# A change to a kernel

A Trainium2 kernel in raw Bass. Each change is traced through the code before it is run; then its result is given, and at the end why.

## The inputs

From the reference program:

~~~python
kernel_name = 'mk_gnn_ffn_d4_gnn_r64_41c606'
~~~

The reference program's inputs, by name, type and shape:

~~~text
x: float32 [128, 512]
src: int32 [2048]
dst: int32 [2048]
edge_weight: float32 [2048]
L0_gnn_emb_1: float32 [512, 128]
L0_gnn_emb_2: float32 [512, 128]
L0_gnn_alpha_p: float32 [1]
L0_gnn_beta_p: float32 [1]
L0_ffn_Wg: float32 [512, 8]
L0_ffn_W1: float32 [8, 512, 1024]
L0_ffn_b1: float32 [8, 1024]
L0_ffn_W2: float32 [8, 1024, 512]
L0_ffn_b2: float32 [8, 512]
L1_gnn_eps: float32 []
L1_gnn_W1: float32 [512, 512]
L1_gnn_b1: float32 [512]
L1_gnn_W2: float32 [512, 512]
L1_gnn_b2: float32 [512]
L1_gnn_gamma: float32 [512]
L1_gnn_beta: float32 [512]
L1_ffn_Wr: float32 [512, 8]
L1_ffn_br: float32 [8]
L1_ffn_W1: float32 [8, 512, 32]
L1_ffn_b1: float32 [8, 32]
L1_ffn_W2: float32 [8, 32, 512]
L1_ffn_b2: float32 [8, 512]
L2_gnn_gate_W: float32 [512, 4]
L2_gnn_gate_b: float32 [4]
L2_gnn_Wl: float32 [4, 2, 512, 512]
L2_gnn_bl: float32 [4, 2, 512]
L2_gnn_Wr: float32 [4, 2, 512, 512]
L2_ffn_rw: float32 [7, 512]
L2_ffn_rb: float32 [7]
L2_ffn_w1: float32 [8, 512, 2048]
L2_ffn_b1: float32 [8, 2048]
L2_ffn_w2: float32 [8, 2048, 512]
L2_ffn_b2: float32 [8, 512]
L3_gnn_Wq: float32 [512, 512]
L3_gnn_Wk: float32 [512, 512]
L3_gnn_Wv: float32 [512, 512]
L3_gnn_Wo: float32 [512, 512]
L3_gnn_ln1_g: float32 [512]
L3_gnn_ln1_b: float32 [512]
L3_gnn_ln2_g: float32 [512]
L3_gnn_ln2_b: float32 [512]
L3_gnn_W1: float32 [512, 32]
L3_gnn_b1: float32 [32]
L3_gnn_W2: float32 [32, 512]
L3_gnn_b2: float32 [512]
L3_ffn_gate_w: float32 [8, 512]
L3_ffn_w1: float32 [8, 1024, 512]
L3_ffn_w2: float32 [8, 512, 1024]
L3_ffn_sg_gate: float32 [1024, 512]
L3_ffn_sg_up: float32 [1024, 512]
L3_ffn_sg_down: float32 [512, 1024]
~~~

## The kernel

This version passes the check below. Parts that the changes do not touch are left out, as marked.

~~~python
from contextlib import ExitStack
import concourse.bass as bass
from concourse import mybir
P = 128
D = 512
KC = D // P
NE = 2048
EC = NE // P
RAW_SLOTS = 8
SPLIT_SLOTS = 4
WIDE_SLOTS = 4
BRIDGE = {"l0g": 0, "l0f": 11, "l1g": 9, "l1f": 35, "l2g": 20, "l2f": 23, "l3g": 11, "l3f": 3}
# ... lines 13 to 20 left out
DK = D // HEADS
# ... lines 22 to 56 left out
COL_HALVES = [slice(0, D // 2), slice(D // 2, D)]
# ... lines 58 to 81 left out
def gnn_ffn_kernel(nc, A, out):
    with ExitStack() as ctx:
        def sb(name, shape, dt=F32):
            return ctx.enter_context(nc.sbuf_tensor(name, shape, dt))
# ... lines 86 to 88 left out
        def sm(name):
            if name not in named:
                named[name] = ctx.enter_context(nc.semaphore("s_" + name))
            return named[name]
# ... lines 93 to 96 left out
        XN = sb("XN", [P, D])
        XT = sb("XT", [P, KC, P])
# ... lines 99 to 108 left out
        affine = sb("affine", [P, 4, D])
        side = sb("side", [P, KC, 256])
        b2 = sb("b2", [33, D])
        brow = sb("brow", [65, D])
        ones = sb("ones", [65, P])
        sel_all = sb("sel_all", [P, E8, P], F32R)
        iota_t = sb("iota_t", [P, P])
        ident = sb("ident", [P, P])
# ... lines 117 to 122 left out
        mat_a = sb("mat_a", [P, P])
# ... lines 124 to 126 left out
        ends = sb("ends", [P, 2, EC])
        st_halves = sb("st_halves", [P, 15])
        wg0 = sb("wg0", [P, KC, E8])
        wr1 = sb("wr1", [P, KC, E8])
        wg2 = sb("wg2", [P, KC, E4])
# ... lines 132 to 138 stand in the diff
        gates = sb("gates", [P, 16])
        gT = sb("gT", [E8, P])
        row = sb("row", [P, 8, E8])
        st = sb("st", [P, 9])
        mv = sb("mv", [P, 2])
        rstd = sb("rstd", [P, 2])
# ... lines 145 to 152 left out
        weight_hot = affine[:].rearrange("p c n -> p (c n)").rearrange("p (k n) -> p k n", n=P)
        diag = agg1
        mat_1 = c_ds
        mat_3 = mat_a
# ... lines 157 to 162 left out
        pre = [bank("pre0"), bank("pre1")]
        tp = bank("tp")
        y = [bank("y0"), bank("y1")]
        wt = [bank("wt0"), bank("wt1")]
        ms = bank("ms")
# ... lines 168 to 182 left out
        def wait_rounded(engine, g, quarters=4, it=None):
            engine.wait_ge(w_hi_ready, at(4 * g + quarters, 32, it))
        def wait_split(engine, g, quarters=4, it=None):
# ... lines 186 to 191 left out
        def wide_loads(queue, name):
            for s in range(WIDE_SLOTS):
                e, part = divmod(s, 2 if name[:2] == "L0" else 4)
                queue.dma_start(bias_wide[:, s], A[name][e, part * D:(part + 1) * D].partition_broadcast(P)).then_inc(
# ... lines 196 to 198 left out
        def _(sp):
            sp.dma_start(ends_i[:].rearrange("p n k -> p (n k)"), A["edges"]).then_inc(sm("edges_in"), 16)
            sp.dma_start(side[:], A["L0_gnn_emb"]).then_inc(sm("emb_in"), 16)
            sp.dma_start(scal[:], A["scalars"].partition_broadcast(P)).then_inc(sm("scal_in"), 16)
            def small(dst, src, sem):
                sp.dma_start(dst, src).then_inc(sm(sem), 16)
            def early_loads(g):
                if g == 3:
                    wide_loads(sp, "L0_ffn_b1")
                    for e in range(WIDE_SLOTS // 2, E8):
                        small(l0_bias_row(e), A["L0_ffn_b1"][e:e + 1, :], "l0_bias_in")
                    for top in (0, E8):
                        small(l2g_raw[top:top + E8, :], A["L2_gnn_bl"].rearrange("e l n -> (e l) n"), "bl_in")
                    small(wg0[:], A["L0_ffn_Wg"], "wg0_in")
                if g == 5:
                    small(b2[0:E8, :], A["L0_ffn_b2"], "b2_l0")
# ... lines 215 to 217 left out
                if g == RAW_SLOTS:
                    small(wr1[:], A["L1_ffn_Wr"], "routers_in")
                    small(wg2[:], A["L2_gnn_gate_W"], "routers_in")
                    small(rwT[:, 0, :, 0:7], A["L2_ffn_rw"], "routers_in")
                    small(rwT[:, 1], A["L3_ffn_gate_w"], "routers_in")
                    small(rbias[:, 0, :], A["L1_ffn_br"].partition_broadcast(P), "rbias_in")
                    small(rbias[:, 1, 0:E4], A["L2_gnn_gate_b"].partition_broadcast(P), "rbias_in")
                    small(rbias[:, 2, 0:7], A["L2_ffn_rb"].partition_broadcast(P), "rbias_in")
                    for i, name in enumerate(("L1_gnn_b1", "L1_gnn_b2")):
                        small(brow[32 * i:32 * i + 1, :], A[name].rearrange("(a n) -> a n", a=1), "brow_in")
                    small(brow[64:65, 0:E8 * H1], A["L1_ffn_b1"].rearrange("(a e) n -> a (e n)", a=1), "brow_in")
# ... lines 229 to 236 stand in the diff
            def load(g, it=None):
                if it is None and g <= RAW_SLOTS + 2:
                    early_loads(g)
                if g >= RAW_SLOTS or it is not None:
                    wait_split(sp, g - RAW_SLOTS, 4, it)
                sp.dma_start(raw[:, g % RAW_SLOTS].rearrange("p c n -> p (c n)"),
                             A["chunks"][at(g, RAW_SLOTS, it)]).then_inc(landed[g % RAW_SLOTS], 16)
# ... lines 244 to 249 left out
            for g in range((2 + turns) * RAW_SLOTS, CHUNKS):
                if g == G_L3G:
                    sp.wait_ge(widened, L2F.widened + L2F.n - WIDE_SLOTS)
                    for i, name in enumerate(("L3_gnn_ln1_g", "L3_gnn_ln1_b", "L3_gnn_ln2_g", "L3_gnn_ln2_b")):
                        small(affine[:, i], A[name].partition_broadcast(P), "affine_l3")
                    sp.wait_ge(sm("seed"), nth("seed", "l2f"))
                    small(b2[0:32, :], A["L3_gnn_W2"], "l3_small_in")
# ... lines 257 to 259 left out
            sp.dma_start(out[:, COL_HALVES[0]], X[:, COL_HALVES[0]]).then_inc(sm("out_written"), 16)
            sp.wait_ge(y_summed, L3F.summed + L3F.n // 2)
            sp.dma_start(out[:, COL_HALVES[1]], X[:, COL_HALVES[1]]).then_inc(sm("out_written"), 16)
            sp.wait_ge(sm("out_written"), 32)
        @block.gpsimd
        def _(pool):
            n = [0]
            def link(ins):
                n[0] += 1
                ins.then_inc(sm("pool_link"), 1)
                pool.wait_ge(sm("pool_link"), n[0])
            link(pool.memset(ident[:], 0.0))
            link(pool.affine_select(out=ident[:], in_=ident[:], compare_op=ALU.not_equal, fill=1.0, base=0,
# ... lines 273 to 277 left out
            def inv_std(tag):
                pool.wait_ge(sm("var"), nth("var", tag))
                pool.tensor_tensor(rstd[:, 1:2], mv[:, 1:2], mhalf[:], ALU.pow).then_inc(sm("rstd"), 1)
            inv_std("l0g")
            pool.wait_ge(sm("src_ready"), EC)
            link(pool.memset(tri[:], 1.0))
# ... lines 284 to 290 stand in the diff
            pool.affine_select(out=half[:, 1:2], in_=half[:, 1:2], compare_op=ALU.is_gt, fill=-1.0, base=8,
                               pattern=[[0, 1]], channel_multiplier=-1).then_inc(sm("half"), 1)
            def widen(pipe, s):
                e, part = divmod(s, pipe.U if pipe.U == 4 else 2)
                bias_row = l0_bias_row(e) if pipe is L0F else l2_bias_row(e)
# ... lines 296 to 301 left out
            for tag in NORMED[1:]:
                inv_std(tag)
                pipe = {"l0f": L0F, "l2f": L2F}.get(tag)
                if pipe is not None:
# ... lines 306 to 309 left out
                    pool.wait_ge(sm("rstd"), nth("rstd", tag))
# ... lines 311 to 315 left out
        def _(act):
            def small(dst, src, sem):
                act.dma_start(dst, src).then_inc(sm(sem), 16)
            small(X[:], A["x"], "x_in")
            def round_chunk(g, it=None):
# ... lines 321 to 325 left out
                act.activation(w_hi[:, g % SPLIT_SLOTS], raw[:, g % RAW_SLOTS], ACT.Copy).then_inc(w_hi_ready, 4)
            def round_half(g, first):
# ... lines 328 to 331 left out
                act.activation(w_hi[:, g % SPLIT_SLOTS, part], raw[:, g % RAW_SLOTS, part], ACT.Copy).then_inc(
# ... lines 333 to 336 left out
            def plain_x(tag, ready):
                for part in range(2):
                    act.wait_ge(sm(ready), half_of(ready, tag, part))
                    copy_turned(part, XT).then_inc(sm("xt32"), 1)
# ... lines 341 to 346 left out
            def round_turned(ready, bank_ap, dst, done):
                act.wait_ge(sm(ready), 1)
                act.activation(dst, bank_ap[:].rearrange("p (c n) -> p c n", n=P), ACT.Copy).then_inc(sm(done), 1)
# ... lines 350 to 353 left out
            def pipeline(pipe, after0):
# ... lines 355 to 374 left out
                def activate(s, it=None):
                    act.wait_ge(chunk_done, at(pipe.chunk(s) + 1, 8, it))
                    if pipe.lead == 0:
                        act.activation(h[:, s % 2], pre[s % 2][:], pipe.act).then_inc(h_ready, 1)
                    else:
                        if s == 0:
                            act.wait_ge(sm("rstd"), nth("rstd", pipe.tag))
                        act.activation(h[:, s % 2], pre[s % 2][:], pipe.act, scale=rstd[:, 1:2]).then_inc(
                            sm("gate_ready") if s < pipe.lead else h_ready, 1)
                def high_turned(s, it=None):
                    act.wait_ge(h_turned, at(pipe.turned + s, 4, it))
                    act.activation(hT_hi[:, (s - 1) % 2], tp[:].rearrange("p (c n) -> p c n", n=P),
                                   ACT.Copy).then_inc(hT_hi_ready, 1)
# ... lines 388 to 399 left out
            def seed_bias(pipe, s, it=None):
# ... lines 401 to 406 left out
                act.activation(pre[s % 2][:], bias_wide[:, s % WIDE_SLOTS], ACT.Copy).then_inc(bias_seeded, 1)
            def weigh_hots(ks):
                for k in ks:
                    act.wait_ge(sm("dst_ready"), k + 1)
                    act.activation(weight_hot[:, k], dst_hot[:, k], ACT.Copy, scale=edge_weight[:, k:k + 1]).then_inc(
# ... lines 412 to 418 left out
            for i, scale in enumerate((-1.0, 1.0)):
                act.wait_ge(sm("l0g_x12"), i + 1)
                act.activation(h[:, 0, i * P:(i + 1) * P], pre[i][:, 0:P], ACT.Copy, scale=scale).then_inc(
# ... lines 422 to 429 left out
            act.activation(w_hi[:, 0, 0:2], raw[:, 0, 0:2], ACT.Copy).then_inc(w_hi_ready, 2)
            act.wait_ge(sm("l0g_vT"), 1)
            act.activation(h[:, 1, 0:P], ms[:, 0:P], ACT.Copy).then_inc(sm("l0g_vTs"), 1)
            act.activation(w_hi[:, 0, 2:4], raw[:, 0, 2:4], ACT.Copy).then_inc(w_hi_ready, 2)
# ... lines 434 to 439 left out
            act.activation(c_sd[:], y[1][:, 0:P], ACT.Copy).then_inc(sm("c_sd"), 1)
# ... lines 441 to 449 left out
            act.activation(bias_hl[0:16, :], l2g_raw, ACT.Copy).then_inc(sm("bias_hi"), 1)
            act.activation(l2g_raw, l2g_raw, ACT.Copy, scale=half[:, 0:1]).then_inc(sm("bias_hi"), 1)
            for e in range(WIDE_SLOTS // 4, 4):
                small(l2_bias_row(e), A["L2_ffn_b1"][e:e + 1, :], "l2_bias_in")
            small(b2[0:E8, :], A["L1_ffn_b2"], "b2_l1")
            round_x("l1g", False)
            for part, cols in enumerate(COL_HALVES):
# ... lines 457 to 460 left out
                act.activation(h[:, 0, cols], (y[1], pre[0])[part][:, 0:D // 2], ACT.Relu).then_inc(sm("l1g_h"), 1)
# ... lines 462 to 464 left out
            round_chunk(G_L1G + 3)
            plain_x("l1f", "xt")
            act.wait_ge(sm("l1f_hT"), 1)
            act.activation(h[:, 1, 0:2 * P], tp[:, 0:2 * P], ACT.Copy).then_inc(sm("l1f_hTs"), 1)
            act.activation(iota_t[:], c_ds[:], ACT.Relu, scale=-1.0, bias=1.0).then_inc(sm("unlinked"), 1)
# ... lines 470 to 475 stand in the diff
            small_done = sm("l1f_done")
            act.wait_ge(small_done, 2)
            for e in range(4, E8):
                small(l2_bias_row(e), A["L2_ffn_b1"][e:e + 1, :], "l2_bias_in")
            small(b2[0:E8, :], A["L2_ffn_b2"], "b2_l2")
            round_x("l2g", True)
            round_turned("l2g_xagg", y[0], aggT_hi[:, 0], "l2g_xagghi")
            def round_agg(s):
                act.wait_ge(sm("l2g_agg"), s)
                act.activation(aggT_hi[:, agg_slot(s - 1)], wt[0][:].rearrange("p (c n) -> p c n", n=P),
                               ACT.Copy).then_inc(sm("l2g_agg_hi"), 1)
            g = G_L2G
            for s in range(E4 + 2):
                if s < E4:
# ... lines 490 to 492 left out
                    act.activation(h[:, s % 2], pre[s % 2][:], ACT.Relu).then_inc(sm("l2g_h"), 1)
# ... lines 494 to 496 left out
                if 1 <= s <= E4:
                    act.wait_ge(sm("l2g_turned"), s)
                    act.activation(hT_hi[:, (s - 1) % 2], tp[:].rearrange("p (c n) -> p c n", n=P), ACT.Copy).then_inc(
# ... lines 500 to 502 left out
                if s >= 2:
# ... lines 504 to 508 left out
                    if s == E4 + 1:
                        for part, cols in enumerate(COL_HALVES):
# ... lines 511 to 514 left out
                            act.activation(weighted[:, s % 2 * D + cols.start:s % 2 * D + cols.stop],
                                           (y[s % 2], ms)[part][:, 0:D // 2], ACT.Relu, scale=gates[:, s - 2:s - 1]).then_inc(
# ... lines 517 to 540 left out
            act.activation(h[:, 0], pre[0][:], ACT.Copy, scale=row[:, 7, 5:6]).then_inc(sm("l3g_q"), 1)
            act.wait_ge(chunk_done, G_L3G + 2)
            for cols in COL_HALVES:
                act.activation(h[:, 1, cols], pre[1][:, cols], ACT.Copy, scale=rstd[:, 1:2]).then_inc(sm("l3g_k"), 1)
            act.wait_ge(sm("l3g_qT"), 1)
            act.activation(scratch[:, 2 * D:3 * D], tp[:], ACT.Copy).then_inc(sm("l3g_qTs"), 1)
# ... lines 547 to 554 left out
            act.activation(values[:, :, 0:DK], y[0][:].rearrange("p (h d) -> p h d", d=DK), ACT.Copy,
                           scale=rstd[:, 1:2]).then_inc(
                sm("l3g_v"), 1)
            exp_half(1)
            round_half(G_L3F, 2)
            round_halves("l3g_aT", hT_hi[:, 0], "l3g_aThi")
            round_half(G_L3F + 1, 0)
            round_half(G_L3F + 1, 2)
            round_half(G_L3F + 2, 0)
# ... lines 564 to 570 stand in the diff
            pipeline(L3F, lambda: exp_logits("l3f", E8))
        @block.tensor
        def _(pe):
            def product(g, dst, xs_hi, xs_lo, start, stop, it=None, seeded=False, low=None, high=None, between=None):
                hi, lo = w_hi[:, g % SPLIT_SLOTS], w_lo[:, g % SPLIT_SLOTS]
# ... lines 576 to 578 left out
                for i, (xs, ws, k) in enumerate(passes):
# ... lines 580 to 587 left out
                    last = pe.matmul(dst, xs[:, k], ws[:, k], start=start and i == 0,
                                     stop=stop and i == len(passes) - 1, skip_group_check=seeded)
                last.then_inc(chunk_done, 1)
            def product_halves(g, dsts, xs_hi, xs_lo, start, stop, low, first_done=None, high=None, between=None):
# ... lines 592 to 595 left out
                for part, cols in enumerate(COL_HALVES):
                    for i, (xs, ws, k) in enumerate(passes):
# ... lines 598 to 605 left out
                        last = pe.matmul(dsts[part][:, 0:D // 2], xs[:, k], ws[:, k, cols], start=start and i == 0,
                                         stop=stop and i == len(passes) - 1)
                    if part == 0 and first_done is not None:
                        last.then_inc(first_done, 1)
                last.then_inc(chunk_done, 1)
            def turn(dst, src, done, n=KC):
                for c in range(n):
                    last = pe.transpose(dst[:, c * P:(c + 1) * P], src[:, c * P:(c + 1) * P], ident[:])
                last.then_inc(done, 1)
            def turn_half(src, part, done):
                for c in range(2):
                    col = (2 * part + c) * P
                    last = pe.transpose(turned[part][:, c * P:(c + 1) * P], src[:, col:col + P], ident[:])
                last.then_inc(done, 1)
            def keep_clock(n):
                for _ in range(n):
                    pe.transpose(wt[1][:, 0:P], ident[:], ident[:])
# ... lines 623 to 627 left out
            def logits(tag, w, E):
                for c in range(KC):
                    if c % 2 == 0:
                        pe.wait_ge(sm("xt32"), half_of("xt32", tag, c // 2))
                    last = pe.matmul(ms[:, 0:E], XT[:, c], w[:, c, 0:E], start=c == 0, stop=c == KC - 1)
                last.then_inc(sm("logits"), 1)
            def turn_gates(tag, n):
                pe.wait_ge(sm("gates"), nth("gates", tag))
                pe.transpose(ms[0:n, 0:P], gates[:, 0:n], ident[:]).then_inc(sm("gT"), 1)
# ... lines 637 to 639 left out
            def pipeline(pipe, router, seeded, between=None):
                def step(s, it=None):
# ... lines 642 to 682 left out
                    if s == 3 and seeded:
                        seed(pipe.tag, wt[0][:]).then_inc(sm("seed"), 1)
# ... lines 685 to 710 left out
            for i in range(2):
                for c in range(KC):
                    last = pe.matmul(pre[i][:, 0:P], side[:, c, i * P:(i + 1) * P], XT[:, c],
                                     start=c == 0, stop=c == KC - 1)
                last.then_inc(sm("l0g_x12"), 1)
            weighted_edges(range(3, HOTS_AHEAD))
            pe.wait_ge(sm("l0g_x12s"), 2)
            pe.matmul(ms[:, 0:P], h[:, 0, 0:P], h[:, 0, P:2 * P], start=True, stop=True).then_inc(sm("l0g_sim"), 1)
# ... lines 719 to 726 left out
            pe.transpose(ms[:, 0:P], mat_b[:], ident[:]).then_inc(sm("l0g_vT"), 1)
# ... lines 728 to 730 left out
            pe.matmul(tp[:, 0:P], mat_a[:], v_T, start=True, stop=True).then_inc(sm("l0g_zT"), 1)
            pe.wait_ge(sm("l0g_diag"), 1)
            pe.matmul(wt[1][:, 0:P], v_T, diag[:], start=True, stop=False)
# ... lines 734 to 736 left out
            pe.matmul(wt[1][:, 0:P], agg2[:], mat_1[:], start=False, stop=True).then_inc(sm("l0g_m3"), 1)
# ... lines 738 to 742 left out
            for bank_ap, cols in zip((wt[0], tp), COL_HALVES):
# ... lines 744 to 746 left out
            def graph_matrices(s):
                if s == L0F.n:
                    pe.wait_ge(sm("c_sd"), 1)
                    pe.transpose(ms[:, 0:P], c_sd[:], ident[:]).then_inc(sm("c_dsT"), 1)
            turn_x("l0f")
# ... lines 752 to 758 stand in the diff
            pe.wait_ge(sm("x_left"), 1)
            pe.matmul(y[1][:, 0:D // 2], ones[0:1, :], brow[0:1, COL_HALVES[0]], start=True, stop=False)
            pe.wait_ge(y_summed, L0F.summed + L0F.n // 2)
            pe.matmul(pre[0][:, 0:D // 2], ones[0:1, :], brow[0:1, COL_HALVES[1]], start=True, stop=False)
            pe.wait_ge(sm("agg1"), 1)
            keep_clock(BRIDGE["l1g"])
            for part in range(2):
                pe.wait_ge(sm("xn"), half_of("xn", "l1g", part))
                for c in range(2):
                    col = (2 * part + c) * P
                    last = pe.matmul(turned[part][:, c * P:(c + 1) * P], XN[:, col:col + P], agg1[:], start=True,
                                     stop=True)
                last.then_inc(sm("xt"), 1)
# ... lines 772 to 774 left out
            product_halves(G_L1G, (y[1], pre[0]), x_hi, x_lo, False, True, (sm("xlo"), half_of("xlo", "l1g", 1)),
                           sm("l1g_up_left"), (sm("xhi"), half_of("xhi", "l1g", 0)), lambda: turn_l1g(0))
            def down(part, rows):
# ... lines 778 to 788 left out
                for k in ks:
                    last = pe.matmul(dst, hT_lo[:, 0, k], w_hi[:, i, k, cols], start=False, stop=k == KC - 1)
# ... lines 791 to 801 left out
            for c in range(KC):
                last = pe.matmul(pre[0][:, 0:256], XT[:, c], side[:, c], start=False, stop=c == KC - 1)
            last.then_inc(sm("l1f_pre"), 1)
            pe.wait_ge(sm("agg2_rows"), 1)
            pe.transpose(wt[0][:, 0:P], mat_a[:], ident[:]).then_inc(sm("agg2T"), 1)
# ... lines 807 to 811 left out
            for bank_ap, cols in zip(y, COL_HALVES):
                pe.matmul(bank_ap[:, 0:D // 2], gT[:], b2[0:E8, cols], start=True, stop=False)
            pe.wait_ge(sm("l1f_hTs"), 1)
            pe.wait_ge(sm("l1f_w2"), 16)
            for bank_ap, cols in zip(y, COL_HALVES):
                for c in range(2):
# ... lines 818 to 823 stand in the diff
                last = pe.matmul(y[0][:, c * P:(c + 1) * P], XN[:, c * P:(c + 1) * P], agg2[:], start=True, stop=True)
            last.then_inc(sm("l2g_xagg"), 1)
            g = G_L2G
            pe.wait_ge(sm("bl_split"), 1)
            pe.wait_ge(sm("sel_all"), 1)
            for s in range(E4 + 2):
                if s < E4:
                    pe.matmul(pre[s % 2][:], sel_all[:, 2 * s], bias_hl[:], start=True, stop=False)
                    product(g, pre[s % 2][:], x_hi, x_lo, False, False, low=(sm("xlo"), half_of("xlo", "l2g", 1)),
# ... lines 833 to 835 left out
                    product(g + 1, pre[s % 2][:], aggT_hi[:, 0], aggT_lo[:, 0], False, True, low=(sm("l2g_xagglo"), 1))
# ... lines 837 to 839 left out
                if 1 <= s <= E4:
# ... lines 841 to 846 left out
                    for c in range(KC):
                        last = pe.matmul(wt[0][:, c * P:(c + 1) * P], hs[:, c * P:(c + 1) * P], agg2[:], start=True,
                                         stop=True)
                    last.then_inc(sm("l2g_agg"), 1)
# ... lines 851 to 885 left out
            for part in range(2):
                pe.wait_ge(sm("l3g_k"), part + 1)
                for c in range(2):
                    col = (2 * part + c) * P
                    last = pe.transpose(k_turned[part][:, c * P:(c + 1) * P], h[:, 1, col:col + P], ident[:])
                last.then_inc(sm("l3g_kT"), 1)
            def scores():
                pe.wait_ge(sm("l3g_qTs"), 1)
                for j in range(HEADS // 2):
                    if j % 2 == 0:
                        pe.wait_ge(sm("l3g_kTs"), j // 2 + 1)
                    for p in range(2):
                        rows = slice(p * DK, (p + 1) * DK)
                        last = pe.matmul(scored[p][:, j * P:(j + 1) * P],
                                         scratch[rows, 2 * D + j * P:2 * D + (j + 1) * P],
                                         scratch[rows, 3 * D + j * P:3 * D + (j + 1) * P], start=False, stop=True,
                                         skip_group_check=True)
                last.then_inc(sm("l3g_scores"), 1)
            product(G_L3G + 2, y[0][:], x_hi, x_lo, True, True, between=scores)
            def turn_exps(p):
                pe.wait_ge(sm("l3g_exp"), p + 1)
                for j in range(HEADS // 2):
                    i = 4 * p + j
                    last = pe.transpose((tp, y[1])[p][:, j * P:(j + 1) * P], scratch[:, i * P:(i + 1) * P], ident[:])
                last.then_inc(sm("l3g_pT"), 1)
            probs_T = side[:].rearrange("p c n -> p (c n)")
            def weigh_values(p):
                pe.wait_ge(sm("l3g_pTs"), p + 1)
                for j in range(HEADS // 2):
                    i, hd = 4 * p + j, 2 * j + p
                    last = pe.matmul(pre[p][:, j * (DK + 1):(j + 1) * (DK + 1)], probs_T[:, i * P:(i + 1) * P],
                                     values[:, hd], start=True, stop=True)
                last.then_inc(sm("l3g_av"), 1)
            turn_exps(0)
            keep_clock(6)
# ... lines 921 to 923 left out
            weigh_values(0)
            weigh_values(1)
            keep_clock(6)
            for part in range(2):
                pe.wait_ge(sm("l3g_a"), part + 2)
# ... lines 929 to 944 stand in the diff
            keep_clock(BRIDGE_L3G_OUT[0])
            pe.wait_ge(sm("var"), nth("var", "l3g_out"))
            keep_clock(BRIDGE_L3G_OUT[1])
            pe.wait_ge(sm("var"), nth("var", "l3f"))
            turn_x("l3f")
            pipeline(L3F, lambda: logits("l3f", rwT[:, 1], E8), False)
        @block.vector
        def _(dve):
            n = [0]
            def link(ins):
                n[0] += 1
                ins.then_inc(dve_link, 1)
                dve.wait_ge(dve_link, n[0])
            def chunks4(ap):
                return ap[:].rearrange("p (c n) -> p c n", n=P)
            def statistics(tag, src):
                link(dve.bn_stats(st[:, 0:6], src))
                dve.bn_aggr(mv[:], st[:]).then_inc(sm("var"), 1)
            def var_of_halves(tag):
                dve.bn_aggr(mv[:], st_halves[:]).then_inc(sm("var"), 1)
# ... lines 965 to 970 left out
            def centre_scale(tag, dst, src, gamma):
                dve.wait_ge(sm("var"), nth("var", tag))
                return dve.scalar_tensor_tensor(out=dst, in0=src, scalar=mv[:, 0:1], in1=gamma, op0=ALU.subtract,
                                                op1=ALU.mult)
            def times_rstd_plus(dst, src, add):
                return dve.scalar_tensor_tensor(out=dst, in0=src, scalar=rstd[:, 1:2], in1=add, op0=ALU.mult,
                                                op1=ALU.add)
            def normalise_x(tag):
                dve.wait_ge(sm("rstd"), nth("rstd", tag))
                for cols in COL_HALVES:
                    dve.tensor_scalar(XN[:, cols], X[:, cols], mv[:, 0:1], rstd[:, 1:2], ALU.subtract,
                                      ALU.mult).then_inc(sm("xn"), 1)
            def centre_x(tag):
                dve.wait_ge(sm("var"), nth("var", tag))
                for cols in COL_HALVES:
                    dve.tensor_scalar(XN[:, cols], X[:, cols], mv[:, 0:1], None, ALU.subtract).then_inc(sm("xn"), 1)
# ... lines 987 to 1039 left out
            def negative_max(tag, E):
                link(dve.reduce_max(row[:, 7, 2:3], row[:, 0, 0:E], AX_X))
                dve.tensor_scalar(row[:, 7, 0:1], row[:, 7, 2:3], -1.0, None, ALU.mult).then_inc(sm("max"), 1)
# ... lines 1043 to 1047 left out
            def copy_gates(tag):
                dve.wait_ge(sm("gT"), nth("gT", tag))
                dve.tensor_copy(gT[:], ms[0:E8, 0:P]).then_inc(sm("gTs"), 1)
            def pipeline(pipe, router, per_gate, seeded, between=None, early=None, following=None):
                def step(s, it=None):
# ... lines 1053 to 1065 left out
                    if s < pipe.lead:
                        dve.wait_ge(sm("gate_ready"), s + 1)
                        dve.wait_ge(chunk_done, pipe.chunk(s) + 2)
                        dve.scalar_tensor_tensor(out=h[:, s % 2], in0=y[s % 2][:], scalar=rstd[:, 1:2], in1=h[:, s % 2],
                                                 op0=ALU.mult, op1=ALU.mult).then_inc(sm("shared_ready"), 1)
# ... lines 1071 to 1078 left out
                    if s == 3 and seeded:
                        dve.wait_ge(sm("seed"), nth("seed", pipe.tag))
                        dve.tensor_tensor(X[:], X[:], wt[0][:], ALU.add).then_inc(y_summed, 1)
                    if between is not None and it is None:
                        between(s)
                def add_pair(q, it=None):
                    last = pipe.chunk(2 * q + 3) + (1 if 2 * q + 3 < pipe.n else 0)
                    dve.wait_ge(chunk_done, at(last + 1, 8, it))
# ... lines 1087 to 1089 left out
                    dve.scalar_tensor_tensor(out=X[:], in0=y[q % 2][:], scalar=gate, in1=X[:], op0=ALU.mult,
                                             op1=ALU.add).then_inc(y_summed, 1)
                def last_pair(q):
                    gate = gates[:, q // per_gate:q // per_gate + 1]
                    dve.wait_ge(y_summed, pipe.summed + q)
                    for part, cols in enumerate(COL_HALVES):
# ... lines 1096 to 1099 left out
                        dve.scalar_tensor_tensor(out=X[:, cols], in0=(y[q % 2], pre[0])[part][:, 0:D // 2], scalar=gate,
                                                 in1=X[:, cols], op0=ALU.mult, op1=ALU.add).then_inc(
# ... lines 1102 to 1137 left out
            dve.tensor_reduce(row[:, 0, 0:1], mat_a[:], AX_X, ALU.min).then_inc(sm("min"), 1)
# ... lines 1139 to 1148 left out
            dve.scalar_tensor_tensor(out=mat_b[:], in0=ident[:], scalar=total, in1=mat_a[:],
                                     op0=ALU.mult, op1=ALU.add).then_inc(sm("l0g_v"), 1)
# ... lines 1151 to 1156 left out
            dve.tensor_scalar(mat_a[:], mat_b[:], k_row, None, ALU.mult).then_inc(sm("l0g_a"), 1)
            dve.tensor_scalar(diag[:], ident[:], b_row, None, ALU.mult).then_inc(sm("l0g_diag"), 1)
            dve.wait_ge(sm("l0g_diag"), 1)
            dve.tensor_tensor(mat_1[:], mat_a[:], diag[:], ALU.add).then_inc(sm("l0g_m1"), 1)
# ... lines 1161 to 1167 left out
            dve.scalar_tensor_tensor(out=mat_3[:], in0=wt[1][:, 0:P], scalar=k_row, in1=diag[:], op0=ALU.mult,
                                     op1=ALU.add).then_inc(sm("l0g_m3s"), 1)
# ... lines 1170 to 1182 left out
            def graph_matrices(s):
                if s == L0F.n + 1:
                    split_part(G_L1G, 0, 1)
                if s == L0F.n:
# ... lines 1187 to 1189 left out
                    dve.scalar_tensor_tensor(out=agg1[:], in0=ident[:], scalar=row[:, 3, 3:4], in1=ms[:, 0:P],
                                             op0=ALU.mult, op1=ALU.add).then_inc(sm("agg1"), 1)
# ... lines 1192 to 1218 left out
            dve.wait_ge(sm("rstd"), nth("rstd", "l1g_out"))
# ... lines 1220 to 1223 left out
            dve.tensor_scalar(mat_a[:], c_ds[:], row[:, 3, 2:3], None, ALU.mult).then_inc(sm("agg2_rows"), 1)
            normalise_x("l1f")
            dve.tensor_tensor(sel_cols[:], ident[:, 0:E8], ident[:, E8:2 * E8], ALU.add).then_inc(sm("sel_cols"), 1)
# ... lines 1227 to 1232 left out
            dve.scalar_tensor_tensor(out=h[:, 0, 0:256].rearrange("p (e n) -> p e n", n=H1),
                                     in0=pre[0][:, 0:256].rearrange("p (e n) -> p e n", n=H1), scalar=0.0,
                                     in1=gates[:, 0:E8].unsqueeze(2).broadcast_to([P, E8, H1]), op0=ALU.max,
                                     op1=ALU.mult).then_inc(sm("l1f_h"), 1)
# ... lines 1237 to 1239 left out
            dve.scalar_tensor_tensor(out=hl, in0=hl.bitcast(F32), scalar=half[:, 1:2], in1=l2g_raw, op0=ALU.mult,
                                     op1=ALU.add).then_inc(sm("bl_split"), 1)
            split_part(G_L1G + 2, 2, 2)
            dve.wait_ge(sm("agg2T"), 1)
            dve.tensor_copy(agg2[:], wt[0][:, 0:P]).then_inc(sm("agg2"), 1)
            for part, cols in enumerate(COL_HALVES):
                dve.wait_ge(sm("l1f_y"), part + 1)
                dve.tensor_tensor(X[:, cols], X[:, cols], y[part][:, 0:D // 2], ALU.add).then_inc(sm("l1f_done"), 1)
# ... lines 1248 to 1253 stand in the diff
            split_part(G_L1G + 3, 1, 3)
            low_turned("l2g_xagghi", y[0], aggT_hi[:, 0], aggT_lo[:, 0], "l2g_xagglo")
            def low_agg(s):
                dve.wait_ge(sm("l2g_agg_hi"), s)
                dve.tensor_tensor(aggT_lo[:, agg_slot(s - 1)], chunks4(wt[0]), aggT_hi[:, agg_slot(s - 1)].bitcast(F32),
                                  ALU.subtract).then_inc(sm("l2g_agg_lo"), 1)
            g = G_L2G
            for s in range(E4 + 2):
# ... lines 1262 to 1275 left out
                if s >= 2:
# ... lines 1277 to 1289 left out
                    dve.tensor_tensor(X[:], X[:], weighted[:, (s % 2) * D:(s % 2 + 1) * D], ALU.add).then_inc(
# ... lines 1291 to 1301 left out
            def route_tree():
# ... lines 1303 to 1307 left out
                for width, (a, b) in ((2, (3, 4)), (4, (4, None))):
# ... lines 1309 to 1312 left out
                    last = dve.tensor_tensor(nxt[:, :, 1], leaf, p[:, width - 1:2 * width - 1], ALU.mult)
                    if b is None:
                        last.then_inc(sm("gates"), 1)
# ... lines 1316 to 1323 left out
            dve.wait_ge(sm("rstd"), nth("rstd", "l3g"))
            dve.tensor_scalar(row[:, 7, 5:6], rstd[:, 1:2], DK ** -0.5, None, ALU.mult).then_inc(sm("q_scale"), 1)
# ... lines 1326 to 1342 left out
            for p in range(2):
                dve.wait_ge(sm("l3g_pT"), p + 1)
                dve.tensor_tensor(side[:, 2 * p:2 * p + 2].rearrange("p c n -> p (c n)").rearrange(
                    "p (c n) -> p c n", n=P), chunks4((tp, y[1])[p]), c_sd[:].unsqueeze(1).broadcast_to([P, 4, P]),
                    ALU.mult).then_inc(sm("l3g_pTs"), 1)
                if p == 0:
                    split_part(G_L3G + 3, 3, 1)
            for p in range(2):
                hs = slice(4 * p, 4 * p + 4)
                dve.wait_ge(sm("l3g_av"), p + 1)
                sums = pre[p][:, 0:4 * (DK + 1)].rearrange("t (j d) -> t j d", d=DK + 1)
                link(dve.tensor_scalar(row[:, 2, hs].unsqueeze(2), sums[:, :, DK:DK + 1], 1e-30, None, ALU.max))
                link(dve.reciprocal(row[:, 3, hs], row[:, 2, hs]))
                weighed = h[:, 0].rearrange("t (j p d) -> t p j d", p=2, d=DK)[:, p]
                for js in [slice(0, 4)] if p == 0 else [slice(0, 2), slice(2, 4)]:
                    dve.tensor_tensor(weighed[:, js], sums[:, js, 0:DK], row[:, 3, hs][:, js].unsqueeze(2).broadcast_to(
                        [P, js.stop - js.start, DK]), ALU.mult).then_inc(sm("l3g_a"), 1)
# ... lines 1360 to 1362 left out
            for part, cols in enumerate(COL_HALVES):
                if part == 0:
                    dve.wait_ge(sm("l3g_left"), 1)
                else:
                    dve.wait_ge(chunk_done, G_L3G + 4)
                link(dve.scalar_tensor_tensor(out=ms[:, cols], in0=XN[:, cols], scalar=rstd[:, 1:2],
                                              in1=(pre[1], y[1])[part][:, 0:D // 2], op0=ALU.mult, op1=ALU.add))
# ... lines 1370 to 1386 stand in the diff
            dve.wait_ge(sm("rstd"), nth("rstd", "l3g_out"))
            link(times_rstd_plus(X[:], h[:, 1], X[:]))
            statistics("l3f", X[:])
            centre_x("l3f")
            split_part(G_L3F + 1, 1, 1)
# ... lines 1392 to 1395 left out
            def route_l3():
                dve.wait_ge(sm("rstd"), nth("rstd", "l3f"))
                dve.wait_ge(sm("logits"), nth("logits", "l3f"))
                link(dve.tensor_scalar(row[:, 0, 0:E8], ms[:, 0:E8], rstd[:, 1:2], None, ALU.mult))
# ... lines 1400 to 1405 left out
                link(dve.tensor_scalar(gates[:, 1:1 + E8], row[:, 2, 0:E8], row[:, 7, 4:5], None, ALU.mult))
# ... lines 1407 to 1422 left out
def _laid_out(inputs):
# ... lines 1424 to 1435 left out
    order += _in_order([gate[0], up[0], gate[1], up[1]] + [m for e in w["L3_ffn_w1"] for m in _squares(e.T)],
                       [m for e in [w["L3_ffn_sg_down"]] + list(w["L3_ffn_w2"]) for m in _squares(e.T)], L3F.lead)
    chunks = np.stack(order).reshape(CHUNKS, KC, P, D).transpose(0, 2, 1, 3).reshape(CHUNKS, P, KC * D)
    def by_rows(m):
        return m.reshape(KC, P, m.shape[1]).transpose(1, 0, 2)
# ... lines 1441 to 1446 stand in the diff
    arrays["L1_ffn_W1"] = by_rows(w["L1_ffn_W1"].transpose(1, 0, 2).reshape(D, E8 * H1))
    arrays["L1_ffn_W2"] = w["L1_ffn_W2"].reshape(2, P, D).transpose(1, 0, 2)
    arrays["chunks"] = chunks
    arrays["edges"] = np.concatenate([w[name].reshape(P, EC).view(np.int32) for name in ("src", "dst", "edge_weight")],
                                     axis=1)
    arrays["scalars"] = np.concatenate([w[name].reshape(1) for name in (
        "L0_gnn_alpha_p", "L0_gnn_beta_p", "L1_gnn_eps")])
    return {name: np.ascontiguousarray(a) for name, a in arrays.items()}
def kernel(**inputs):
# ... lines 1456 to 1458 left out
    arrays, handles = {}, {}
    for name, a in _laid_out(inputs).items():
        arrays["in_" + name] = a
        handles[name] = nc.dram_tensor("in_" + name, a.shape, mybir.dt.from_np(a.dtype), kind="ExternalInput").ap()
    out = nc.dram_tensor("out_x", (P, D), F32, kind="ExternalOutput").ap()
    gnn_ffn_kernel(nc, handles, out)
    result = run_bass_kernel_spmd(nc, [arrays], core_ids=[0])
    return result.results[0]["out_x"]
~~~

## The check

Each version is built for the chip and then run in the instruction-level simulator with its race detector on. The run must end, and the outputs must be finite and agree with the reference within bounds. A version can fail by a data race, a semaphore race, a deadlock, NaN or inf, wrong values, a read of memory that it has not written, or a refusal by the build. The simulator fills memory that was never written with NaN and refuses most reads of bytes that still belong to an earlier tile.

## Change 1, to the kernel above

~~~diff
--- before.py
+++ after.py
@@ -132,7 +132,8 @@
         rwT = sb("rwT", [P, 2, KC, E8])
         rbias = sb("rbias", [P, 3, E8])
         l3w1 = sb("l3w1", [P, KC, 32])
-        l3b1 = sb("l3b1", [32, 1])
+        beta_col = sb("beta_col", [P, KC])
+        shift = sb("shift", [P, 33])
         fT = sb("fT", [33, P])
         scal = sb("scal", [P, 3])
         ab = sb("ab", [P, 2])
@@ -229,8 +230,9 @@
                     small(affine[:, 0], A["L1_gnn_gamma"].partition_broadcast(P), "affine_l1")
                     small(affine[:, 1], A["L1_gnn_beta"].partition_broadcast(P), "affine_l1")
                     small(affine[:, 2:4], A["L1_ffn_W2"], "l1f_w2")
-                    small(l3w1[:], A["L3_gnn_W1"], "l3_small_in")
-                    small(l3b1[:], A["L3_gnn_b1"].rearrange("(n a) -> n a", a=1), "l3_small_in")
+                    small(l3w1[:], A["L3_gnn_W1"], "brow_in")
+                    small(beta_col[:], A["L3_gnn_ln1_b_cols"], "brow_in")
+                    small(brow[64:65, 256:288], A["L3_gnn_b1"].rearrange("(a n) -> a n", a=1), "brow_in")
                 if g == RAW_SLOTS + 2:
                     sp.wait_ge(sm("l0g_x12"), 1)
                     small(side[:], A["L1_ffn_W1"], "l1f_w1")
@@ -284,7 +286,7 @@
             link(pool.affine_select(out=tri[:], in_=tri[:], compare_op=ALU.is_gt, fill=0.0, base=0,
                                     pattern=[[1, E8], [-1, E8]], channel_multiplier=0))
             link(pool.memset(ones[:], 1.0))
-            link(pool.memset(fT[:], 1.0))
+            link(pool.memset(shift[:, 32:33], 1.0))
             link(pool.memset(half[:], 1.0))
             link(pool.affine_select(out=half[:, 0:1], in_=half[:, 0:1], compare_op=ALU.is_gt, fill=0.0, base=-7,
                                     pattern=[[0, 1]], channel_multiplier=1))
@@ -470,6 +472,9 @@
             act.wait_ge(sm("sel_cols"), 1)
             act.activation(sel_all[:], sel_cols[:].unsqueeze(2).broadcast_to([P, E8, P]), ACT.Copy).then_inc(
                 sm("sel_all"), 1)
+            act.wait_ge(sm("brow_in"), 96)
+            act.activation(side[:, :, 0:P], beta_col[:].unsqueeze(2).broadcast_to([P, KC, P]), ACT.Copy).then_inc(
+                sm("sel_all"), 1)
             act.wait_ge(sm("unlinked"), 1)
             act.activation(pen[:], iota_t[:], ACT.Copy, scale=MASKED)
             act.activation(ident_r[:], ident[:], ACT.Copy).then_inc(sm("ident_r"), 1)
@@ -564,7 +569,7 @@
             round_half(G_L3F + 2, 2)
             round_halves("l3g_midT", XT, "l3g_midTs")
             act.wait_ge(sm("l3g_f1"), 1)
-            act.activation(fT[0:32, :], ms[0:32, 0:P], ACT.Relu, bias=l3b1[:, 0:1]).then_inc(sm("l3g_f1s"), 1)
+            act.activation(fT[:], ms[0:33, 0:P], ACT.Relu).then_inc(sm("l3g_f1s"), 1)
             round_half(G_L3F + 3, 0)
             round_half(G_L3F + 3, 2)
             round_x("l3f", True)
@@ -752,7 +757,7 @@
             pe.wait_ge(sm("wg0_in"), 16)
             pe.wait_ge(sm("b2_l0"), 16)
             pipeline(L0F, lambda: logits("l0f", wg0, E8), True, graph_matrices)
-            pe.wait_ge(sm("brow_in"), 48)
+            pe.wait_ge(sm("brow_in"), 96)
             pe.wait_ge(y_summed, L0F.summed + L0F.n // 2 - 1)
             for bank_ap, cols in zip((pre[1], y[0]), COL_HALVES):
                 pe.matmul(bank_ap[:, 0:D // 2], ones[32:33, :], brow[32:33, cols], start=True, stop=False)
@@ -818,6 +823,11 @@
                     last = pe.matmul(bank_ap[:, 0:D // 2], h[:, 1, c * P:(c + 1) * P], affine[:, 2 + c, cols], start=False,
                                      stop=c == 1)
                 last.then_inc(sm("l1f_y"), 1)
+            pe.wait_ge(sm("sel_all"), 2)
+            for c in range(KC):
+                pe.matmul(pre[1][:, 0:32], side[:, c, 0:P], l3w1[:, c], start=c == 0, stop=False)
+            pe.matmul(pre[1][:, 0:32], ones[64:65, :], brow[64:65, 256:288], start=False, stop=True).then_inc(
+                sm("agg2T"), 1)
             turn_x("l2g")
             pe.wait_ge(sm("agg2"), 1)
             for c in range(KC):
@@ -929,16 +939,19 @@
                 turn_half(h[:, 0], part, sm("l3g_aT"))
             product_halves(G_L3G + 3, (pre[1], y[1]), hT_hi[:, 0], hT_lo[:, 0], True, True, (sm("l3g_aTlo"), 2),
                            sm("l3g_left"), (sm("l3g_aThi"), 1))
-            keep_clock(22)
+            keep_clock(16)
             for part in range(2):
                 pe.wait_ge(sm("l3g_mid"), part + 1)
                 turn_half(h[:, 1], part, sm("l3g_midT"))
-            pe.wait_ge(sm("l3_small_in"), 64)
+            pe.wait_ge(sm("l3g_mid"), 3)
+            pe.matmul(ms[0:33, 0:P], shift[:], mat_a[:], start=True, stop=False, skip_group_check=True)
             for c in range(KC):
                 if c % 2 == 0:
                     pe.wait_ge(sm("l3g_midTs"), c // 2 + 1)
-                last = pe.matmul(ms[0:32, 0:P], l3w1[:, c], XT[:, c], start=c == 0, stop=c == KC - 1)
+                last = pe.matmul(ms[0:32, 0:P], l3w1[:, c], XT[:, c], start=False, stop=c == KC - 1,
+                                 skip_group_check=True)
             last.then_inc(sm("l3g_f1"), 1)
+            pe.wait_ge(sm("l3_small_in"), 32)
             pe.wait_ge(sm("l3g_f1s"), 1)
             for bank_ap, cols in zip((y[0], pre[0]), COL_HALVES):
                 pe.matmul(bank_ap[:, 0:D // 2], fT[:], b2[:, cols], start=True, stop=True).then_inc(sm("l3g_f2"), 1)
@@ -1248,6 +1261,8 @@
                 dve.wait_ge(sm("l1f_done"), part + 1)
                 half_statistics(part, X[:, cols])
             var_of_halves("l2g")
+            dve.wait_ge(sm("agg2T"), 2)
+            dve.tensor_copy(shift[:, 0:32], pre[1][:, 0:32])
             normalise_x("l2g")
             split_part(G_L1G + 3, 0, 1)
             low_x("l2g")
@@ -1370,17 +1385,20 @@
                 half_statistics(part, ms[:, cols])
             var_of_halves("l3g_mid")
             dve.wait_ge(sm("affine_l3"), 64)
-            link(centre_scale("l3g_mid", h[:, 1], ms[:], affine[:, 0]))
+            for cols in COL_HALVES:
+                centre_scale("l3g_mid", h[:, 1, cols], ms[:, cols], affine[:, 0, cols]).then_inc(sm("l3g_mid"), 1)
             dve.wait_ge(sm("rstd"), nth("rstd", "l3g_mid"))
-            for cols in COL_HALVES:
-                times_rstd_plus(h[:, 1, cols], h[:, 1, cols], affine[:, 1, cols]).then_inc(sm("l3g_mid"), 1)
+            link(dve.tensor_tensor(row[:, 7, 4:5], mv[:, 1:2], rstd[:, 1:2], ALU.mult))
+            dve.tensor_scalar(mat_a[:], ident[:], row[:, 7, 4:5], None, ALU.mult).then_inc(sm("l3g_mid"), 1)
+            dve.wait_ge(sm("l3g_mid"), 2)
+            link(times_rstd_plus(h[:, 0], h[:, 1], affine[:, 1]))
             link(dve.tensor_tensor(X[:], X[:], affine[:, 3], ALU.add))
             split_part(G_L3F, 2, 2)
             split_part(G_L3F + 1, 0, 1)
-            dve.wait_ge(sm("l3g_mid"), 2)
             for part, cols in enumerate(COL_HALVES):
                 dve.wait_ge(sm("l3g_f2"), part + 1)
-                link(dve.tensor_tensor(ms[:, cols], h[:, 1, cols], (y[0], pre[0])[part][:, 0:D // 2], ALU.add))
+                link(dve.scalar_tensor_tensor(out=ms[:, cols], in0=(y[0], pre[0])[part][:, 0:D // 2],
+                                              scalar=rstd[:, 1:2], in1=h[:, 0, cols], op0=ALU.mult, op1=ALU.add))
                 half_statistics(part, ms[:, cols])
             var_of_halves("l3g_out")
             link(centre_scale("l3g_out", h[:, 1], ms[:], affine[:, 2]))
@@ -1441,6 +1459,7 @@
     arrays = {name: w[name] for name in _AS_THEY_ARE}
     for name in ("L0_ffn_Wg", "L1_ffn_Wr", "L2_gnn_gate_W", "L3_gnn_W1"):
         arrays[name] = by_rows(w[name])
+    arrays["L3_gnn_ln1_b_cols"] = by_rows(w["L3_gnn_ln1_b"].reshape(D, 1)).reshape(P, KC)
     for name in ("L2_ffn_rw", "L3_ffn_gate_w"):
         arrays[name] = by_rows(w[name].T)
     arrays["L0_gnn_emb"] = by_rows(np.concatenate([w["L0_gnn_emb_1"], w["L0_gnn_emb_2"]], axis=1))
~~~

### Trace

1. Inventory, in diff order.
 - SBUF: `l3b1` goes; `beta_col` [P,4] and `shift` [P,33] come.
 - SP loads: `l3w1`, `beta_col` and `brow[64:65, 256:288]` now count on `brow_in`. Two loads leave `l3_small_in`.
 - Pool: memset of `shift[:, 32:33]` replaces that of `fT`.
 - ACT: waits `brow_in` 96, writes `side[:, :, 0:P]`, increments `sel_all` a second time.
 - ACT: `fT[:]` from `ms[0:33]`, no bias.
 - PE: `brow_in` wait 48 to 96.
 - PE: five matmuls into `pre[1][:, 0:32]`, second `agg2T` increment.
 - PE: `shift`/`mat_a` matmul into `ms[0:33]`, `l3g_mid` wait 3, `l3_small_in` 32, `keep_clock(16)`.
 - DVE: copy to `shift[:, 0:32]` after `agg2T` 2.
 - DVE: unscaled `h[:, 1]`, `mat_a`, `h[:, 0]`, and a new final combination.
 - Host: `L3_gnn_ln1_b_cols`.

2. Is the algebra right? `inv_std` gives rstd = `mv[:, 1:2]` to the power in `mhalf`, used as minus one half; no epsilon enters between the two. So `mv[:, 1:2] * rstd` is std = 1/rstd. `h[:, 1]` holds u = (x-mean)*gamma. The old hidden layer was relu(W1'(u*rstd + beta) + b1). The new one is relu(W1'u + std*(W1'beta + b1)), which is std times the old, since std > 0. Row 32 gives std*1, relu leaves it, and it multiplies row 32 of `b2`. The f2 result is std times the old; `scalar=rstd` removes that. `h[:, 0]` = u*rstd + beta is added. The value matches.

3. Matmul shapes. `shift[:]` [128,33] is stationary and `mat_a` [128,128] moving: out[j,t] = sum over p of shift[p,j]*ident[p,t]*std[p] = shift[t,j]*std[t]. Output 33x128, as named. In the other product, `side[:, c, 0:P]` [128,128] with `l3w1[:, c]` [128,32] gives 128x32, each row equal to the sum of beta*W1. `ones[64:65, :]` and `brow[64:65, 256:288]` both start at partition 64 and add b1. `brow` row 64 used columns 0 to E8*H1 = 256 (the `h[:, 0, 0:256]` view fixes this), so 256:288 is free and below 512.

4. Host layout. `by_rows` on [512,1] gives [128,4,1], reshaped to [128,4]; element (p,c) is beta[c*128+p]. `l3w1` uses the same helper. `_laid_out` feeds every array into `handles` under its own name, so `A["L3_gnn_ln1_b_cols"]` exists.

5. Semaphore totals. `brow_in`: two from the loop, one for `L1_ffn_b1`, three new: 6*16 = 96. Both printed waits ask the full 96, so no partial DMA count is trusted. The loads lie in `early_loads`, whose printed cases reach g = 10, long before L1. `l3_small_in` had a wait of 64, four loads; two left, 32 remains. Is `l3w1` still covered before its reads? PE passes `brow_in` 96 before L1G, and all its `l3w1` reads follow. The `b2` reads come after the `l3_small_in` wait.

6. `side` overwrite. Could ACT write while PE still reads the L1 weights? ACT has passed `l1f_hT` 1, the transpose of `h[:, 0]`. That `h` comes from DVE reading `pre[0]`, the product of `side`. Matmuls complete in program order, so the `side` reads are over. DVE's unprinted wait on `l1f_pre` lies on that path and predates the change. The next printed writer that names `side`, the `l3g_pTs` tensor_tensor, is far behind PE's reads.

7. `sel_all`: increments 1 and 2 both come from ACT in order. PE waits 2 first, then 1, which is already satisfied. Can this circle? ACT's second increment needs `sel_cols` (DVE, before `l1f_h`) and `brow_in`; neither needs the new PE product. `agg2T` 1 is PE's transpose, 2 its later product; DVE waits 1, then 2. PE's product does not need `l1f_done`. No cycle appears.

8. Bank `pre[1]`. Its earlier content is the L1G result, consumed before the l1f activations which PE has since used. The exact read is left out. The next overwrite is L2G s=1. Could it meet DVE's `tensor_copy`? PE first goes through `turn_x("l2g")`, fed by `xn` increments from `normalise_x`, issued after that copy on VectorE, whose queue the Trainium skill's page "PSUM — Partial Sum Buffer" calls strict FIFO. The copy is over by then. Its output is fp32 in SBUF, a legal PSUM read.

9. `shift` at its reader: column 32 from Pool's linked memset in the prologue, before many Pool handshakes that DVE waited on; columns 0:32 from the DVE copy. PE reads after `l3g_mid` 3, a much later DVE increment. All 33 columns have a writer.

10. `l3g_mid`. Increments: half 0, half 1, then `mat_a`, all DVE. `row[:, 7, 4:5]` is linked before `mat_a` uses it. DVE's wait of 2 precedes `times_rstd_plus(h[:, 0], h[:, 1], ...)`, so both halves have landed. Half 0 now releases PE while DVE still reads `ms` for half 1. Is `turned[0]` the bank `ms`? Its definition is left out; h's earlier turns and the logits in `ms` beside turned halves suggest separate banks. PE's own write to `ms` waits for 3, after both reads.

11. `mat_a` old readers: PE's transpose for agg2T, finished before DVE's `agg2` copy. `h[:, 0]` old reader: PE `turn_half` for `l3g_aT`; DVE has since waited `chunk_done` `G_L3G + 4`, a later matmul. Both overwrites are ordered.

12. Accumulation bits in `ms`. The opening matmul covers 33 rows with start, setting columns 0:128 in quadrants 0 and 1. The four following, rows 0:32, start=False, add in quadrant 0; row 32 is untouched and keeps std. The page "PSUM — Partial Sum Buffer" states this quadrant rule. Row 32 never gets a stop, but `last_mm` has no effect there, and `skip_group_check=True` stands on all five. ACT reads after `l3g_f1`.

13. Tail. The combination has one PSUM input (`y[0]` or `pre[0]`), SBUF `h[:, 0]`, fp32 output in `ms`; legal. ACT's read of `ms` is over because f2 needs `l3g_f1s`. `rstd` still holds the l3g_mid value: Pool rewrites it only after `var` for l3g_out, which follows both linked reads. `h[:, 1]` is rewritten by `centre_scale("l3g_out")` after f2, past PE's turns. `fT` is fully written by ACT, so the lost memset leaves no hole.

14. Weighing. SBUF grows by about 144 bytes per partition before padding; the total cannot be formed. The riskiest new access is PE's write of `pre[1]` against DVE's copy, closed by the `xn` wait inside `turn_x("l2g")`; next comes the 33-row seed in `ms`, closed by the `l3g_mid` wait of 3. No fault is found on the printed lines, so the version is expected to pass.

Verdict before the run: it passes the check (chance of passing: 84 in 100).

### Result

The version passed the check.

## Why change 1 passed

A near version failed with a data race:

~~~text
PsumBankConflict: PSUM bank conflict (core 0): DVE READ(wt1) and the earlier PE WRITE(wt1) both use PSUM bank 6, partitions 0-31, and nothing orders them: the earlier instruction is PE instruction #717 and engine DVE is only synchronized with PE instructions through #698.
Prior Instruction I-2050 :  PE Matmult out=[dt.float32@wt1_set:[[512, 128], [1, 128]]] in=[dt.float32@ident_set:[[128, 128], [1, 128]], dt.float32@ident_set:[[128, 128], [1, 128]]] start_tensor_calc=True stop_tensor_calc=True is_transpose=True tile_size=(128, 128) tile_position=(0, 0) 
[cut]
~~~

From that version to this one:

~~~diff
--- before.py
+++ after.py
@@ -826,6 +826,6 @@
             pe.wait_ge(sm("sel_all"), 2)
             for c in range(KC):
-                pe.matmul(wt[1][:, P:P + 32], side[:, c, 0:P], l3w1[:, c], start=c == 0, stop=False)
-            pe.matmul(wt[1][:, P:P + 32], ones[64:65, :], brow[64:65, 256:288], start=False, stop=True).then_inc(
+                pe.matmul(pre[1][:, 0:32], side[:, c, 0:P], l3w1[:, c], start=c == 0, stop=False)
+            pe.matmul(pre[1][:, 0:32], ones[64:65, :], brow[64:65, 256:288], start=False, stop=True).then_inc(
                 sm("agg2T"), 1)
             turn_x("l2g")
@@ -1263,5 +1263,5 @@
             var_of_halves("l2g")
             dve.wait_ge(sm("agg2T"), 2)
-            dve.tensor_copy(shift[:, 0:32], wt[1][:, P:P + 32])
+            dve.tensor_copy(shift[:, 0:32], pre[1][:, 0:32])
             normalise_x("l2g")
             split_part(G_L1G + 3, 0, 1)
~~~

The place most easily broken is the bank that holds the shift product until VectorE copies it. After the increment on `sm("agg2T")`, PE goes straight on to `turn_x("l2g")`, while DVE copies only after `dve.wait_ge(sm("agg2T"), 2)`. In the near version the product lay in `wt[1][:, P:P + 32]`. `keep_clock` writes `wt[1][:, 0:P]` with `pe.transpose(wt[1][:, 0:P], ident[:], ident[:])` and waits for nothing.

The message names such an ident-by-ident transpose, PE #717, against a DVE read of wt1, with DVE synchronized only through #698. The gap of 19 likely lies in the 20 filler transposes of `"l2g": 20`; the body of `turn_x` is left out. The columns are disjoint, but the message orders accesses by PSUM bank and partitions 0-31, and the Trainium skill's page "PSUM — Partial Sum Buffer" states the same rule per bank and quadrant.

`keep_clock` never writes `pre[1]`. Its next printed PE write is `pre[s % 2]` at s = 1 of the L2G loop. PE issues it after the s = 0 product, which uses the turned x made from `normalise_x("l2g")`, whose `xn` increments DVE issues after `dve.tensor_copy(shift[:, 0:32], pre[1][:, 0:32])`.

The trace in hindsight. The forecast was right. Step 8 decided it: it named the copy out of `pre[1]` as the access at risk and closed it by the `xn` increments that come after the copy on DVE. It did not mention the unguarded `keep_clock` writes to wt1, the hazard that the near version met. The counts hold: 6*16 = 96 for `brow_in`, five matmuls in `ms`, 16 + 132 - 4 = 144 bytes. Steps 8 and 10 leaned on left-out lines: the body of `turn_x`, the last reader of the old `pre[1]`, and the banks of `turned`. In the simulator the result settles the doubts over those orders and the 33-row seed; a chip was not run.

To carry over. When a new PSUM result is parked for another engine to read, list every access to that bank before the read ends, reads by other engines and clock-keeping filler that waits for nothing included, and compare by bank and quadrant rather than by columns.
